# A change to a kernel

A Trainium2 kernel in raw Bass. Each change is traced through the code before it is run; then its result is given, and at the end why.

## The inputs

From the reference program:

~~~python
kernel_name = 'mk_vit_tower_cls_d4_tok_img768_r4_af86bf'
~~~

The reference program's inputs, by name, type and shape:

~~~text
x: float32 [64, 64, 64, 3]
cls_tok: float32 [1, 1, 192]
L0_tok_W: float32 [768, 192]
L0_tok_b: float32 [192]
L0_tok_pos_emb: float32 [16, 192]
L0_attn_qkv_w: float32 [576, 192]
L0_attn_qkv_b: float32 [576]
L0_attn_proj_w: float32 [192, 192]
L0_attn_proj_b: float32 [192]
L0_attn_q_norm_w: float32 [16]
L0_attn_k_norm_w: float32 [16]
L0_ffn_norm1_w: float32 [192]
L0_ffn_w_qkv: float32 [192, 1152]
L0_ffn_w_out: float32 [768, 192]
L0_ffn_norm2_w: float32 [192]
L0_ffn_w_router: float32 [192, 16]
L0_ffn_w_gate_up: float32 [16, 192, 768]
L0_ffn_w_down: float32 [16, 384, 192]
L1_attn_A_real: float32 [192, 64]
L1_attn_A_imag: float32 [192, 64]
L1_attn_B_mat: float32 [192, 64]
L1_attn_C_mat: float32 [192, 64]
L1_attn_log_delta: float32 [192]
L1_ffn_w1: float32 [768, 192]
L1_ffn_b1: float32 [768]
L1_ffn_alpha_w1: float32 [768]
L1_ffn_alpha_a1: float32 [192]
L1_ffn_w2: float32 [192, 768]
L1_ffn_b2: float32 [192]
L1_ffn_alpha_w2: float32 [192]
L1_ffn_alpha_a2: float32 [768]
L2_attn_qkv_w: float32 [576, 192]
L2_attn_qkv_b: float32 [576]
L2_attn_qkv_B: float32 [576, 192]
L2_attn_proj_w: float32 [192, 192]
L2_attn_proj_b: float32 [192]
L2_attn_proj_B: float32 [192, 192]
L2_ffn_moe0_W1: float32 [192, 768]
L2_ffn_moe0_b1: float32 [768]
L2_ffn_moe0_W2: float32 [768, 192]
L2_ffn_moe0_b2: float32 [192]
L2_ffn_A1_W: float32 [5, 192, 768]
L2_ffn_A1_b: float32 [5, 768]
L2_ffn_A2_W: float32 [5, 768, 192]
L2_ffn_A2_b: float32 [5, 192]
L2_ffn_G_W: float32 [6, 192, 2]
L2_ffn_mids: int32 [64]
L3_attn_sp_w: float32 [16, 192]
L3_attn_sp_b: float32 [16]
L3_attn_in_w: float32 [576, 192]
L3_attn_in_b: float32 [576]
L3_attn_out_w: float32 [192, 192]
L3_attn_out_b: float32 [192]
L3_attn_qw: float32 []
L3_ffn_Wg: float32 [192, 4]
L3_ffn_bg: float32 [4]
L3_ffn_W1: float32 [4, 192, 768]
L3_ffn_b1: float32 [4, 768]
L3_ffn_W2: float32 [4, 768, 192]
L3_ffn_b2: float32 [4, 192]
~~~

## The kernel

This version passes the check below. Parts that the changes do not touch are left out, as marked.

~~~python
from contextlib import ExitStack
import numpy as np
import concourse.bass as bass
from concourse import mybir
from concourse.alu_op_type import AluOpType as ALU
F32 = mybir.dt.float32
BF16 = mybir.dt.bfloat16
I32 = mybir.dt.int32
U32 = mybir.dt.uint32
ACT = mybir.ActivationFunctionType
AX_X = mybir.AxisListType.X
B = 64
NP = 16
N = NP + 1
T = B * N
D = 192
# ... lines 17 to 34 left out
KVH = 3
WD = 64
# ... lines 37 to 39 left out
NE = 16
EF = 384
NX = 4
MOE_TILES = (2 * T + NE * 127) // 128
TOP1_TILES = (T + NX * 127) // 128
MASKED = -1e30
class Env:
    def __init__(self, nc, ctx):
        self.nc, self.ctx, self.of_stage = nc, ctx, []
    def sb(self, name, shape, dt=F32):
        return self.ctx.enter_context(self.nc.sbuf_tensor(name, shape, dt))
    def keep_sem(self, name):
        return self.ctx.enter_context(self.nc.semaphore(name))
    def sem(self, name):
        self.of_stage.append(self.nc.alloc_semaphore(name))
        return self.of_stage[-1]
    def idle_products(self, n, bank):
        for _ in range(n):
# ... lines 58 to 68 left out
    def __init__(self, env, name, x, done, counts, var_banks=(1,) * NC):
        self.env, self.x, self.done, self.counts, self.var_banks = env, x, done, counts, var_banks
# ... lines 71 to 85 left out
        nc, env = self.env.nc, self.env
# ... lines 87 to 90 left out
        nc, env = self.env.nc, self.env
# ... lines 92 to 95 left out
        nc, env = self.env.nc, self.env
# ... lines 97 to 101 left out
        nc, env = self.env.nc, self.env
# ... lines 103 to 109 left out
        nc, env = self.env.nc, self.env
# ... lines 111 to 117 left out
        nc, env = self.env.nc, self.env
# ... lines 119 to 121 left out
    def overlapped(self, first, second, engine, start, stop=NC, begun=False):
# ... lines 123 to 128 left out
class Weights:
    def __init__(self, env, region, name, dram):
        self.env, self.region, self.name, self.dram = env, region, name, dram
        self.allocate()
    def sb(self, n, shape, dt=F32):
        return self.region.enter_context(self.env.nc.sbuf_tensor(f"{self.name}_{n}", shape, dt))
    def sem(self, n):
        return self.env.keep_sem(f"{self.name}_{n}")
class NarrowWeights(Weights):
    def allocate(self):
        self.wqkv, self.wo = self.sb("wqkv", [HD, 2, 3 * D]), self.sb("wo", [HD, 2, D])
        self.w_in, self.wo_in = self.sem("w_in"), self.sem("wo_in")
# ... lines 141 to 144 left out
    def load(self, sp):
        sp.dma_start(self.wqkv[:], self.dram["wqkv"]).then_inc(self.w_in, 16)
        sp.dma_start(self.wo[:], self.dram["wo"]).then_inc(self.wo_in, 16)
        if "wsp" in self.dram:
            sp.dma_start(self.wsp[:], self.dram["wsp"]).then_inc(self.wo_in, 16)
            sp.dma_start(self.gate[:, 0:1], self.dram["qw"].broadcast_to([128, 1])).then_inc(self.gate_in, 16)
class WideWeights(Weights):
    def allocate(self):
        self.wq, self.wk = self.sb("wq", [HD, 2, QH * WD]), self.sb("wk", [HD, 2, KVH * 2 * WD])
        self.wv, self.wo = self.sb("wv", [HD, 2, KVH * WD]), self.sb("wo", [128, QH // 2, D])
        self.w_in = self.sem("w_in")
    def load(self, sp):
        for n, w in (("wq", self.wq), ("wk", self.wk), ("wv", self.wv), ("wo", self.wo)):
            sp.dma_start(w[:], self.dram[n]).then_inc(self.w_in, 16)
class QuantisedWeights(Weights):
    def allocate(self):
        NF = FF // 128
        self.w1, self.w2 = self.sb("w1", [HD, 2, FF]), self.sb("w2", [128, NF, D])
        self.rows = self.sb("rows", [(FF + D) // HD, HD])
# ... lines 164 to 168 left out
        self.w_in, self.rows_in, self.m_in, self.inverse_in = (self.sem(n) for n in ("w_in", "rows_in", "m_in", "inverse_in"))
        self.inverse_dram = self.env.nc.dram_tensor(self.name + "_inverse", (FF + D,), F32).ap()
    def load(self, sp):
        d = self.dram
        sp.dma_start(self.rows[0:FF // HD], d["aw1"].rearrange("o (p f) -> (o p) f", f=HD)).then_inc(self.rows_in, 16)
        sp.dma_start(self.rows[FF // HD:], d["aw2"].rearrange("o (p f) -> (o p) f", f=HD)).then_inc(self.rows_in, 16)
        sp.dma_start(self.w1[:], d["w1"]).then_inc(self.w_in, 16)
        sp.dma_start(self.w2[:], d["w2"]).then_inc(self.w_in, 16)
        sp.dma_start(self.m1r[:], d["aa1"].broadcast_to([128, D])).then_inc(self.m_in, 16)
        sp.dma_start(self.m2r[:], d["aa2"].broadcast_to([128, FF])).then_inc(self.m_in, 16)
class ClassWeights(Weights):
    def allocate(self):
        self.w1, self.w2 = self.sb("w1", [HD, 6, 2, FF]), self.sb("w2", [128, 6, FF // 128, D])
        self.gw = self.sb("gw", [HD, 2, NCLS, 2])
        self.gw_in, self.w_in = self.sem("gw_in"), [self.sem(f"w{i}_in") for i in range(6)]
    def load(self, sp):
        sp.dma_start(self.gw[:], self.dram["gw"]).then_inc(self.gw_in, 16)
        for i in range(6):
            w1d = self.dram["p1"] if i == 0 else self.dram["e1"][i - 1]
            w2d = self.dram["p2"] if i == 0 else self.dram["e2"][i - 1]
            sp.dma_start(self.w1[:, i], w1d.rearrange("(a p) f -> p a f", p=HD)).then_inc(self.w_in[i], 16)
            sp.dma_start(self.w2[:, i], w2d.rearrange("(j p) f -> p j f", p=128)).then_inc(self.w_in[i], 16)
class RouterWeights(Weights):
    def allocate(self):
        E = self.dram["wr"].shape[2]
        self.wr, self.small_in = self.sb("wr", [HD, 2, E]), self.sem("small_in")
        if "bg" in self.dram:
            self.bg, self.b2 = self.sb("bg", [128, E]), self.sb("b2", [128, E, D])
    def load(self, sp):
        sp.dma_start(self.wr[:], self.dram["wr"]).then_inc(self.small_in, 16)
        if "bg" in self.dram:
            sp.dma_start(self.bg[:], self.dram["bg"].broadcast_to(self.bg.shape)).then_inc(self.small_in, 16)
            sp.dma_start(self.b2[:], self.dram["b2"].broadcast_to(self.b2.shape)).then_inc(self.small_in, 16)
class ExpertWeights(Weights):
    def allocate(self):
        up, down = self.dram["up"], self.dram["down"]
        self.E, rows = up.shape[0], up.shape[1]
# ... lines 206 to 213 stand in the diff
    link(V.tensor_tensor(out_re, a_re, b_re, ALU.mult))
    link(V.tensor_tensor(tmp, a_im, b_im, ALU.mult))
    link(V.tensor_tensor(out_re, out_re, tmp, ALU.subtract))
# ... lines 217 to 219 left out
class Response:
    def __init__(self, env, region, dram):
        nc = env.nc
        def sb(n, shape):
            return region.enter_context(nc.sbuf_tensor("response_" + n, shape, F32))
        self.env, self.prm_dram = env, dram["prm"]
# ... lines 226 to 245 left out
        V = nc.vector
# ... lines 247 to 249 left out
        def link(ins):
            steps[0] += 1
            ins.then_inc(self.dve_step, 1)
            dve.wait_ge(self.dve_step, steps[0])
# ... lines 254 to 283 left out
    def on_pool(self, pool, part):
        V, t, y, z, tw, sq, prm = self.env.nc.gpsimd, self.t, self.y, self.z, self.tw, self.sq, self.prm
        def link(ins):
            self.steps += 1
            ins.then_inc(self.pool_step, 1)
            pool.wait_ge(self.pool_step, self.steps)
# ... lines 290 to 316 left out
        for i, at, n in ((), ((0, 2, 1), (0, 3, 1), (1, 4, 2), (1, 6, 2), (2, 8, 4), (2, 12, 4), (3, 16, 1)))[part]:
# ... lines 318 to 322 left out
        if part == 1:
            pool.sem_inc(self.ready, 1)
    def sum_up(self, dve):
        dve.wait_ge(self.ready, 1)
        self.env.nc.vector.reduce_sum(self.env.taps[:], self.y[:], AX_X)
def stage_tokens(env, patches, w, pos, response, ahead=()):
    nc = env.nc
    with ExitStack() as ctx:
# ... lines 331 to 337 stand in the diff
        eps_ready = env.sem("eps_ready")
        ln = Norm(env, "tok_ln", env.x, placed, [2 * (c + 1) for c in range(NC)])
        block = ctx.enter_context(nc.Block())
        @block.sync
        def _(sp):
            sp.dma_start(ws[:], w).then_inc(w_in, 16)
# ... lines 344 to 354 stand in the diff
            act.dma_start(env.vec[:], env.vec_dram).then_inc(env.vec_in, 16)
            act.dma_start(posb[:], pos).then_inc(pos_in, 16)
            act.dma_start(response.prm[:], response.prm_dram).then_inc(response.prm_in, 16)
            act.dma_start(env.con[:], env.con_dram).then_inc(env.con_in, 16)
            act.wait_ge(env.vec_in, 16)
            c3 = cols(env, "cls")[0:HD, :]
            nc.scalar.activation(env.h4[:, :, :, 0], c3[:, :, None].broadcast_to([HD, 2, B]), ACT.Copy).then_inc(cls_in, 1)
            response.on_scalar(act)
            act.preload_act_table_set("natural_log_exp_and_others")
            act.wait_ge(eps_ready, 1)
# ... lines 365 to 371 stand in the diff
        @block.tensor
        def _(pe):
            pe.wait_ge(w_in, 16)
# ... lines 375 to 414 left out
def stage_narrow_attention(env, name, weights, rms=False, quantum=False, response=None, ahead=()):
    nc = env.nc
    x, ps = env.x, env.ps
    HP = HN + 1 if quantum else HN
    keys_on_vector = rms or quantum
    with ExitStack() as ctx:
        def sb(n, shape, dt=F32):
            return ctx.enter_context(nc.sbuf_tensor(name + "_" + n, shape, dt))
        def sem(n):
            return env.sem(name + "_" + n)
        wqkv, wo, w_in, wo_in = weights.wqkv, weights.wo, weights.w_in, weights.wo_in
# ... lines 426 to 463 left out
        maxed, shifted, expd, summed, inverted = (sem(n) for n in ("maxed", "shifted", "expd", "summed", "inverted"))
# ... lines 465 to 984 left out
    def __init__(self, env, name, src, dst, w, bank, ready_src=None, per_chunk=1):
        self.bank = env.ps[bank]
        self.env, self.src, self.dst, self.w, self.ready_src, self.per_chunk = env, src, dst, w, ready_src, per_chunk
# ... lines 988 to 993 left out
        nc, env = self.env.nc, self.env
# ... lines 995 to 1000 left out
        nc, env = self.env.nc, self.env
# ... lines 1002 to 1008 left out
        nc, env = self.env.nc, self.env
# ... lines 1010 to 1021 left out
def stage_wide_attention(env, name, weights, ahead=()):
    nc = env.nc
    x, x2, ps = env.x, env.x2, env.ps
    JQ = QH // 2
    R = JQ * N
    KC = KVH * N
    KS = KVH * SLOT
    TQK = JQ + KVH
    NT = TQK + 2
    RB = 4
    with ExitStack() as ctx:
        def sb(n, shape, dt=F32):
            return ctx.enter_context(nc.sbuf_tensor(name + "_" + n, shape, dt))
        def sem(n):
            return env.sem(name + "_" + n)
        wq, wk, wv, wo, w_in = weights.wq, weights.wk, weights.wv, weights.wo, weights.w_in
# ... lines 1038 to 1056 left out
        scored, masked, maxed, shifted, expd, summed, inverted, normed = (
# ... lines 1058 to 1070 left out
        def _(pe):
            def project(c, t):
# ... lines 1073 to 1082 left out
                if t < TQK:
                    w, at, rows = (wq, 128 * t, 128) if t < JQ else (wk, 128 * (t - JQ), 128)
                else:
                    w, at, rows = (wv, 0, 2 * WD) if t == TQK else (wv, 2 * WD, WD)
# ... lines 1087 to 1274 left out
        def _(dve):
            def swap(c, t):
# ... lines 1277 to 1279 left out
                if c == 0:
                    dve.wait_ge(swapped, r + 1)
                    nc.vector.tensor_tensor(raw[:, r % RB].rearrange("p (i n) -> p i n", n=N),
                                            ps[2 + t % 2][:, 0:CW].rearrange("p (i n) -> p i n", n=N),
                                            env.cos[:, None, :].broadcast_to([128, IC, N]), ALU.mult).then_inc(cos_done, 1)
# ... lines 1285 to 1295 left out
            def shift(g):
# ... lines 1297 to 1300 left out
                nc.vector.tensor_tensor(s[:], sc, env.causal[:, None, None, :].broadcast_to([R, 2, GI, KC]), ALU.add).then_inc(masked, 1)
                dve.wait_ge(masked, g + 1)
                nc.vector.reduce_max(mx[:], s[:], AX_X).then_inc(maxed, 1)
                dve.wait_ge(maxed, g + 1)
                nc.vector.tensor_tensor(s[:], s[:], mx[:, :, :, None].broadcast_to([R, 2, GI, KC]), ALU.subtract).then_inc(shifted, 1)
            def normalise(g):
                dve.wait_ge(expd, g + 1)
                nc.vector.reduce_sum(sm[:], s[:], AX_X).then_inc(summed, 1)
                dve.wait_ge(summed, g + 1)
                nc.vector.reciprocal(sm[:], sm[:]).then_inc(inverted, 1)
# ... lines 1311 to 1355 left out
def stage_routed_ffn(env, name, router, experts, src, E, K, TL, norm_out, load_experts=False):
    nc = env.nc
    ps = env.ps
    top2 = K == 2
    RT = 128
    NR = -(-T // RT)
    LAST = T - (NR - 1) * RT
# ... lines 1363 to 1366 left out
    KU = [HD if top2 else HD + 1, HD]
    assert TL * RT >= T * K + E * (RT - 1) - RT + 1 and TL % 2 == 0
    with ExitStack() as ctx:
        def sb(n, shape, dt=F32):
            return ctx.enter_context(nc.sbuf_tensor(name + "_" + n, shape, dt))
        def sem(n):
# ... lines 1373 to 1398 stand in the diff
            sem(n) for n in ("zeroed", "prefix_ready", "rank_ready", "slots_ready", "tiles_ready"))
        xt_ready, xt_moved, scattered = sem("xt_ready"), sem("xt_moved"), sem("scattered")
        w_ready = sem("w_ready")
# ... lines 1402 to 1408 stand in the diff
        norm_at = {}
        for c in range(NC if norm_out else 0):
# ... lines 1411 to 1413 left out
        block = ctx.enter_context(nc.Block())
        def rows(t):
            return LAST if t == NR - 1 else RT
        def wait(eng, s, value):
            if not isinstance(value, int) or value > 0:
                eng.wait_ge(s, value)
        def tiles_loop(eng, body):
            for i in range(2):
                body(i, i, 2)
            with eng.Fori(1, TL // 2 - 2) as it:
                for u in range(2):
                    body(it * 2 + u, u, 2)
            for i in range(TL - 4, TL):
                body(i, i % 2, min(2, TL - 1 - i))
        def i_half(i, p):
# ... lines 1429 to 1439 stand in the diff
            for t in range(NR):
                for a in range(2):
                    last = nc.tensor.matmul(ps[7][0:rows(t), t * E:(t + 1) * E], src[:, a, t * RT:t * RT + rows(t)], wr[:, a], start=a == 0, stop=a == 1)
# ... lines 1443 to 1452 left out
            nc.tensor.matmul(ps[6][:, NR * E:(NR + 1) * E], env.ones, before[:, NR], start=True, stop=True).then_inc(rank_ready, 1)
            def turn_x(i, p):
                pe.wait_ge(x_in[p], i_half(i, p) * 16 + 16)
                wait(pe, x_moved, i)
# ... lines 1457 to 1461 left out
            def up(i, p):
                e = expert(i)
                pe.wait_ge(w_ready, e + 1)
                pe.wait_ge(x_moved, i + 1)
                for u in range(2):
                    if top2:
                        wait(pe, hid_ready if u else acted, i - 1)
                    else:
                        wait(pe, acted, i * 2 + (u - 3))
# ... lines 1471 to 1475 left out
            def turn_hidden(i, p):
                for f in range(HF):
# ... lines 1478 to 1482 left out
                    wait(pe, h_moved, n - 1)
# ... lines 1484 to 1487 left out
            def down(i, p):
                e = expert(i)
                pe.wait_ge(h_moved, i * HF + HF)
                wait(pe, y_moved, i)
                for j in range(NH):
                    last = nc.tensor.matmul(ps[7][:, 0:D], hidt[:, p, j], wd[:, bass.ds(e, 1), j, :].rearrange("p e f -> p (e f)"),
                                            start=j == 0, stop=j == NH - 1)
                last.then_inc(down_ready, 1)
            def norm_steps(t):
# ... lines 1497 to 1503 stand in the diff
            turn_x(0, 0)
            turn_x(1, 1)
            up(0, 0)
            def body(i, p, ahead):
                if ahead >= 1:
                    up(i + 1, 1 - p)
                turn_hidden(i, p)
                if ahead >= 2:
                    turn_x(i + 2, p)
                if not isinstance(i, int) or i >= 1:
                    down(i - 1, 1 - p)
            tiles_loop(pe, body)
            down(TL - 1, 1)
            for t in range(NR):
# ... lines 1518 to 1524 stand in the diff
                    last = nc.tensor.transpose(ps[2 + t % 4][0:HD, a * RT:a * RT + rows(t)], yb[0][0:rows(t), t, a * HD:(a + 1) * HD],
                                               env.ident[0:rows(t), 0:rows(t)])
# ... lines 1527 to 1531 left out
        def _(act):
            for b in range(-(-NR // 2)):
# ... lines 1534 to 1544 stand in the diff
                wait(act, up_ready, i * 2 - 2)
                nc.scalar.activation(xf[0:HD, p].rearrange("p a r -> p (a r)"), ps[0][0:HD, 0:2 * RT], ACT.Copy).then_inc(x_moved, 1)
                if more:
                    load_x(i + 2, p)
            def nonlinear(i, p):
                for u in range(1 if top2 else 2):
                    act.wait_ge(up_ready, i * 2 + (u + 1))
                    if top2:
                        wait(act, hid_ready, i - 1)
                        nc.scalar.activation(gs[:, p], ps[2 + 2 * p][:, 0:BW], ACT.Silu).then_inc(acted, 1)
                    else:
                        wait(act, h_turned, i * HF - HF)
                        nc.scalar.activation(hid[:, p, u * BW:(u + 1) * BW], ps[2 + 2 * p + u][:, 0:BW], ACT.Gelu).then_inc(acted, 1)
            def move_hidden(i, p):
                for f in range(HF):
                    act.wait_ge(h_turned, i * HF + (f + 1))
                    wait(act, down_ready, i - 1)
                    nc.scalar.activation(hidt[:, p, 3 * f:3 * f + 3].rearrange("p j r -> p (j r)"),
                                         ps[(1, 6)[(p * HF + f) % 2]][:, 0:BW], ACT.Copy).then_inc(h_moved, 1)
            act.wait_ge(scattered, 16 * K * NR)
# ... lines 1565 to 1569 left out
            def body(i, p, ahead):
                if ahead >= 1:
                    nonlinear(i + 1, 1 - p)
                move_hidden(i, p)
                if ahead >= 2:
                    move_x(i + 2, p, not isinstance(i, int) or i + 4 < TL)
# ... lines 1576 to 1580 left out
        def _(pool):
            pool.memset(lg[:], 0.0).then_inc(zeroed, 1)
            if not top2:
                pool.wait_ge(zeroed, 1)
# ... lines 1585 to 1607 stand in the diff
            steps = [0]
            def link(ins):
                steps[0] += 1
                ins.then_inc(chain, 1)
# ... lines 1612 to 1626 stand in the diff
                logits = ps[7][0:n, lo * E:hi * E].rearrange("p (t e) -> p t e", e=E)
                if top2:
                    last = V.tensor_copy(lg[0:n, lo:hi], logits)
                else:
                    last = V.tensor_tensor(lg[0:n, lo:hi], logits, bg[0:n, None, :].broadcast_to([n, hi - lo, E]), ALU.add)
            link(last)
            link(V.reduce_max(r0[:], lg[:], AX_X))
            valid = env.valid[:, :, None].broadcast_to([RT, NR, E])
            if top2:
                V.tensor_tensor(pr[:], lg[:], over(r0), ALU.subtract).then_inc(exp_in, 1)
                dve.wait_ge(exp_out, 1)
                link(V.reduce_sum(r0[:], pr[:], AX_X))
                link(V.reciprocal(r0[:], r0[:]))
                link(V.tensor_tensor(pr[:], pr[:], over(r0), ALU.mult))
# ... lines 1641 to 1701 stand in the diff
                wait(dve, h_turned, i - 1)
                V.tensor_tensor(hid[:, p], ps[3 + 2 * p][:, 0:BW], gs[:, p], ALU.mult).then_inc(hid_ready, 1)
            def move_y(i, p):
                dve.wait_ge(down_ready, i + 1)
                wait(dve, y_out[p], i_half(i, p) * 16)
                if top2:
                    V.tensor_copy(ys[:, p], ps[7][:, 0:D]).then_inc(y_moved, 1)
# ... lines 1709 to 1714 stand in the diff
                if top2 and ahead >= 1:
# ... lines 1716 to 1721 stand in the diff
                dve.wait_ge(out_turned, t + 1)
                hc = env.h[:, :, t * RT:t * RT + rows(t)]
                V.tensor_tensor(hc, hc, ps[2 + t % 4][0:HD, 0:2 * RT].rearrange("p (a r) -> p a r", a=2)[:, :, 0:rows(t)], ALU.add)\
                    .then_inc(added, 1)
            def norm_steps(t):
                for part, c in sorted(norm_at.get(t, [])):
                    (ln.centre, ln.scale)[part](dve, c)
# ... lines 1729 to 1737 stand in the diff
                norm_steps(t - 1)
            add(NR - 1)
            norm_steps(NR - 1)
# ... lines 1741 to 1743 left out
def stage_convolution(env, name, quant, ahead=()):
    nc = env.nc
    x, ps = env.x, env.ps
# ... lines 1747 to 1750 left out
    with ExitStack() as ctx:
        def sb(n, shape, dt=F32):
            return ctx.enter_context(nc.sbuf_tensor(name + "_" + n, shape, dt))
        def sem(n):
            return env.sem(name + "_" + n)
# ... lines 1756 to 1765 left out
        def _(sp):
            quant.load(sp)
            sp.wait_ge(inverted, 1)
            sp.dma_start(quant.inverse_dram.rearrange("(p f) -> p f", f=HD), quant.rows[:]).then_inc(inverse_out, 16)
# ... lines 1770 to 1792 left out
        def _(act):
            for n, (a, j) in enumerate(work):
                nc.scalar.activation(diag[:, n], env.ident[0:HD, 0:HD], ACT.Copy, scale=env.taps[:, a, j:j + 1]).then_inc(diag_ready, 1)
            ln.overlapped(ln.square, ln.rstd, act, 0)
        @block.gpsimd
        def _(pool):
            pool.wait_ge(quant.w_in, 32)
# ... lines 1800 to 1804 left out
        def _(dve):
            V = nc.vector
            dve.wait_ge(quant.rows_in, 32)
            V.reciprocal(quant.rows[:], quant.rows[:]).then_inc(inverted, 1)
# ... lines 1809 to 1827 left out
            def link(ins):
                steps[0] += 1
                ins.then_inc(mean_step, 1)
                dve.wait_ge(mean_step, steps[0])
# ... lines 1832 to 1853 left out
def stage_quantised_ffn(env, name, weights):
    nc = env.nc
    x, ps = env.x, env.ps
    NF = FF // 128
    with ExitStack() as ctx:
        def sb(n, shape, dt=F32):
            return ctx.enter_context(nc.sbuf_tensor(name + "_" + n, shape, dt))
        def sem(n):
            return env.sem(name + "_" + n)
# ... lines 1863 to 1971 left out
def stage_class_ffn(env, name, weights, ahead=()):
    nc = env.nc
    x, ps = env.x, env.ps
# ... lines 1975 to 1981 left out
    with ExitStack() as ctx:
        def sb(n, shape, dt=F32):
            return ctx.enter_context(nc.sbuf_tensor(name + "_" + n, shape, dt))
        def sem(n):
            return env.sem(name + "_" + n)
        w1, w2, gw, gw_in, w_in = weights.w1, weights.w2, weights.gw, weights.gw_in, weights.w_in
# ... lines 1988 to 2062 left out
        def _(act):
            act.wait_ge(gw_in, 16)
            nc.scalar.activation(gwx[:].rearrange("p a n g d -> p (a n g) d"),
                                 gw[:].rearrange("p a n g -> p (a n g)")[:, :, None].broadcast_to([HD, 4 * NCLS, HD]), ACT.Copy).then_inc(gw_spread, 1)
# ... lines 2067 to 2071 left out
            nc.scalar.activation(z1[:].rearrange("p n b -> p (n b)"), ps[1][0:HD, 0:XW], ACT.Copy).then_inc(z1_moved, 1)
# ... lines 2073 to 2087 left out
        def _(dve):
            V = nc.vector
            for s in range(NPS):
# ... lines 2091 to 2095 left out
                if s == 0:
                    dve.wait_ge(z1_moved, 1)
                    z0 = ps[0][0:HD, 0:XW].rearrange("p (n b) -> p n b", b=B)
                    V.tensor_tensor(gate[:, 0], z0, z1[:], ALU.is_gt).then_inc(gates_ready, 1)
# ... lines 2100 to 2125 left out
def tiles(v):
    return np.ascontiguousarray(np.asarray(v).reshape(-1, 128).T)
COLS = {}
def slots(v):
# ... lines 2130 to 2132 left out
def pack_columns(parts):
    out, at = [], 0
# ... lines 2135 to 2143 left out
def constants():
# ... lines 2145 to 2155 left out
    cos = np.tile(np.cos(angle), (2, 1)).astype(np.float32)
    sin = np.tile(np.sin(angle) * np.where(d % 2, 1, -1)[:, None], (2, 1)).astype(np.float32)
    causal = np.full((128, KVH * N), MASKED, np.float32)
    r = np.arange(QH // 2 * N)
    kc = np.arange(KVH * N)
    seen = ((r[:, None] // N) // (QH // KVH // 2) == kc[None] // N) & (kc[None] % N <= r[:, None] % N)
    causal[:len(r)][seen] = 0.0
    ones = np.ones((128, 128), np.float32)
    earlier = np.triu(np.ones((128, 128), np.float32), 1)
# ... lines 2165 to 2174 stand in the diff
    with ctx:
        env = Env(nc, ctx)
        env.h = env.sb("h", [HD, 2, T])
        env.h4 = env.h[:, :, :].rearrange("p a (b n) -> p a b n", n=N)
        env.x = env.sb("x", [HD, 2, T])
        env.x2 = env.sb("x2", [HD, 2, T])
        env.taps = env.sb("taps", [HD, 2, N])
        env.sq = env.sb("ln_sq", [HD, 2, 2, CW])
        env.rs = env.sb("ln_rs", [HD, 2, CW])
        env.ln_eps = env.sb("ln_eps", [128, 1])
        env.rms_eps = env.sb("rms_eps", [128, 1])
        env.vec = env.sb("vec", [128, d["vec"].shape[1]])
        env.vec_dram = d["vec"]
        env.vec_in = env.keep_sem("vec_in")
        env.con = env.sb("con", [128, con_n])
        env.con_dram = d["con"]
        env.con_in = env.keep_sem("con_in")
        def con(name, rows):
            a, n = con_at[name]
            return env.con[0:rows, a:a + n]
        env.mean_w, env.head_mask, env.head_mean, env.ident = con("mean_w", HD), con("head_mask", HD), con("head_mean", HD), con("ident", 128)
# ... lines 2196 to 2203 stand in the diff
        env.ps = [env.psall[:, i, :] for i in range(8)]
        def of(name):
            return {n[len(name) + 1:]: ap for n, ap in d.items() if n.startswith(name + "_")}
        moe_router = RouterWeights(env, ctx, "moe_router", of("moe"))
# ... lines 2208 to 2216 left out
        with ExitStack() as region:
            experts = ExpertWeights(env, region, "moe", of("moe"))
            stage_routed_ffn(env, "moe", moe_router, experts, env.x2, NE, 2, MOE_TILES, norm_out=True, load_experts=True)
            env.end_stage()
        with ExitStack() as region:
# ... lines 2222 to 2234 left out
            with ExitStack() as inner:
                f3_router = RouterWeights(env, inner, "f3_router", of("f3"))
                f3 = ExpertWeights(env, inner, "f3", of("f3"))
# ... lines 2238 to 2247 left out
def prepare(inp):
# ... lines 2249 to 2298 left out
    at, con_at = 0, {}
# ... lines 2300 to 2316 left out
~~~

## The check

Each version is built for the chip and then run in the instruction-level simulator with its race detector on. The run must end, and the outputs must be finite and agree with the reference within bounds. A version can fail by a data race, a semaphore race, a deadlock, NaN or inf, wrong values, a read of memory that it has not written, or a refusal by the build. The simulator fills memory that was never written with NaN and refuses most reads of bytes that still belong to an earlier tile. The race detector takes semaphore waits and drains, with what follows from them, as order. Queue order serves between TensorE's matmuls and transposes, except in the row-tile case below; on another engine it does not order a compute instruction's write after an earlier compute instruction's read, whatever the distance. It also counts as data races, when nothing orders them, two engines on one PSUM bank and 32-partition quadrant, reads included; two matmuls from different row tiles of one tiling mode into one bank and quadrant; and two Pool instructions in which different Q7 cores both read or both write the same 16 partitions, the cores being counted from each operand's start partition. A wait on an engine's compute instruction covers its earlier compute instructions. Most reads of SBUF or PSUM bytes last written under another tensor's name are refused, padding included.

## Change 1, to the kernel above

~~~diff
--- before.py
+++ after.py
@@ -206,8 +206,8 @@
         self.wu = self.sb("wu", [rows, self.E, 2, up.shape[3]])
         self.wd = self.sb("wd", [128, self.E, down.shape[1] // 128, D])
         self.w_in = [self.sem(f"w{e}_in") for e in range(self.E)]
-    def load(self, sp):
-        for e in range(self.E):
+    def load(self, sp, some=None):
+        for e in some or range(self.E):
             sp.dma_start(self.wu[:, e], self.dram["up"][e]).then_inc(self.w_in[e], 16)
             sp.dma_start(self.wd[:, e], self.dram["down"][e].rearrange("(j p) f -> p j f", p=128)).then_inc(self.w_in[e], 16)
 def complex_product(link, V, out_re, out_im, a_re, a_im, b_re, b_im, tmp):
@@ -331,7 +331,7 @@
         px = ctx.enter_context(nc.sbuf_tensor("patch_px", [128, NC, KP, IC * NP], F32))
         ws = ctx.enter_context(nc.sbuf_tensor("patch_w", [128, KP, D], F32))
         posb = ctx.enter_context(nc.sbuf_tensor("patch_pos", [HD, 2, NP], F32))
-        zero = ctx.enter_context(nc.sbuf_tensor("slots_zeros", [128, D], F32))
+        zero = ctx.enter_context(nc.sbuf_tensor("slots_zeros", [128, D + 1], F32))
         w_in, pos_in, zero_ready = env.sem("tok_w_in"), env.sem("tok_pos_in"), env.sem("zero_ready")
         px_in = [env.sem(f"tok_px{c}_in") for c in range(NC)]
         posb_ready, embedded, cls_in, placed = (env.sem("tok_" + n) for n in ("posb_ready", "embedded", "cls_placed", "placed"))
@@ -344,11 +344,12 @@
             for c in range(NC):
                 sp.dma_start(px[:, c], patches[c]).then_inc(px_in[c], 16)
             sp.wait_ge(zero_ready, 1)
-            sp.dma_start(env.x_slots.rearrange("(t p) f -> p t f", p=128), zero[:, None, :].broadcast_to([128, MOE_TILES, D]))\
-                .then_inc(env.slots_zero, 16)
+            for slots, tiles in ((env.x_slots["moe"], MOE_TILES), (env.x_slots["f3"], TOP1_TILES)):
+                sp.dma_start(slots.rearrange("(t p) f -> p t f", p=128), zero[:, None, :].broadcast_to([128, tiles, D + 1]))\
+                    .then_inc(env.slots_zero, 16)
             for weights in ahead:
                 weights.load(sp)
-            sp.wait_ge(env.slots_zero, 16)
+            sp.wait_ge(env.slots_zero, 32)
         @block.scalar
         def _(act):
             act.preload_act_table_set("natural_log_exp_and_others")
@@ -365,7 +366,8 @@
             ln.overlapped(ln.square, ln.rstd, act, 0)
         @block.gpsimd
         def _(pool):
-            pool.memset(zero[:], 0.0).then_inc(zero_ready, 1)
+            pool.memset(zero[:, 0:D], 0.0)
+            pool.memset(zero[:, D:D + 1], 2.0 * T).then_inc(zero_ready, 1)
             pool.memset(env.ln_eps[:], LN_EPS)
             pool.memset(env.rms_eps[:], RMS_EPS).then_inc(eps_ready, 1)
             response.on_pool(pool, 0)
@@ -1373,26 +1375,28 @@
             return env.sem(name + "_" + n)
         wr, wu, wd = router.wr, experts.wu, experts.wd
         chosen = sb("chosen", [RT, NR, E])
-        lg, pr, t0, t1, t2, t3 = (sb(n, [RT, NR, E]) for n in ("lg", "pr", "t0", "t1", "t2", "t3"))
+        lg, pr, t1, t2 = (sb(n, [RT, NR, E]) for n in ("lg", "pr", "t1", "t2"))
+        picked, place = sb("picked", [RT, K, NR, E]), sb("place", [RT, K, NR, E])
         before = sb("before", [RT, NR + 1, E])
-        r0, r1 = sb("r0", [RT, NR]), sb("r1", [RT, NR])
+        r0, r2 = sb("r0", [RT, NR]), sb("r2", [RT, K, NR])
         cnt = sb("cnt", [RT, 4, E])
         tile_cmp, tile_sum, tile_expert = sb("tile_cmp", [1, TL, E]), sb("tile_sum", [1, TL]), sb("tile_expert", [1, TL], I32)
         slot = sb("slot", [RT, K, NR], U32)
-        share = sb("share", [RT, 2, NR])
-        xtok = sb("xtok", [RT, NR, D])
-        xs = sb("xs", [RT, 2, D])
+        xtok = sb("xtok", [RT, K, NR, D + 1])
+        xs = sb("xs", [RT, 2, D + 1])
+        back = sb("back", [RT, TL], U32)
         xf = sb("xf", [KU[0], 2, 2, RT])
         hid = sb("hid", [RT, 2, FN])
         hidt = sb("hidt", [128, 2, NH, RT])
         ys = sb("ys", [RT, 2, D])
-        yb = [xtok] + [sb("yb", [RT, NR, D]) for _ in range(K - 1)]
+        yb = [xtok[:, k, :, 0:D] for k in range(K)]
         if top2:
-            top8 = sb("top8", [RT, NR, 8])
+            share = sb("share", [RT, 2, NR])
+            top8, at8, at = sb("top8", [RT, NR, 8]), sb("at8", [RT, NR, 8], U32), sb("at", [RT, K, NR])
             gs = sb("gs", [RT, 2, BW])
         else:
             bg, b2 = router.bg, router.b2
-        x_slots, y_slots = env.x_slots, env.y_slots
+        x_slots, y_rows = env.x_slots[name], env.y_rows
         small_in, w_in = router.small_in, experts.w_in
         routed, exp_in, exp_out, chain = (sem(n) for n in ("routed", "logits_shifted", "logits_exp", "router_steps"))
         zeroed, prefix_ready, rank_ready, slots_ready, tiles_ready = (
@@ -1402,7 +1406,8 @@
         x_in, y_out = [sem("x0_in"), sem("x1_in")], [sem("y0_out"), sem("y1_out")]
         x_turned, x_moved, up_ready, acted, hid_ready, h_turned, h_moved, down_ready, y_moved = (
             sem(n) for n in ("x_turned", "x_moved", "up_ready", "acted", "hid_ready", "hid_turned", "hid_moved", "down_ready", "y_moved"))
-        y_back = [sem(f"y{t}_back") for t in range(NR)]
+        y_back = [sem(f"y{b}_back") for b in range(-(-NR // 2))]
+        numbered, row_taken = sem("numbered"), sem("row_taken")
         summed, weighed, out_turned, added = sem("share_summed"), sem("weighed"), sem("out_turned"), sem("added")
         ones_ready = sem("ones_ready")
         ln = Norm(env, name + "_ln", env.x, added, [-(-(c + 1) * CW // RT) for c in range(NC)])
@@ -1429,11 +1434,29 @@
             return i // 2 if isinstance(i, int) else (i - p) // 2
         @block.sync
         def _(sp):
+            FIRST = 8
             if load_experts:
-                experts.load(sp)
-            for e in range(E):
+                experts.load(sp, range(FIRST))
+            for e in range(min(E, FIRST)):
                 sp.wait_ge(w_in[e], 32)
                 sp.sem_inc(w_ready, 1)
+            if load_experts:
+                for p in range(2):
+                    sp.wait_ge(x_in[p], 16)
+                experts.load(sp, range(FIRST, E))
+            for e in range(FIRST, E):
+                sp.wait_ge(w_in[e], 32)
+                sp.sem_inc(w_ready, 1)
+            for p in range(2):
+                sp.wait_ge(y_out[p], 16 * (TL // 2))
+            for b in range(-(-NR // 2)):
+                for k in range(K):
+                    t, n = 2 * b, min(2, NR - 2 * b)
+                    if rows(t) == RT:
+                        sp.dma_start(yb[k][:, t:t + n], y_rows[k * T + t * RT:k * T + (t + n) * RT, :].rearrange("(t p) d -> p t d", p=RT))\
+                            .then_inc(y_back[b], 16)
+                    else:
+                        sp.dma_start(yb[k][0:LAST, t], y_rows[k * T + t * RT:k * T + T, :]).then_inc(y_back[b], 16)
         @block.tensor
         def _(pe):
             pe.wait_ge(small_in, 16 if top2 else 48)
@@ -1497,7 +1520,7 @@
                 for part, c in sorted(norm_at.get(t, [])):
                     (ln.mean, ln.var)[part](pe, c)
             pe.wait_ge(tiles_ready, 1)
-            pe.wait_ge(xt_moved, -(-NR // 2))
+            pe.wait_ge(xt_moved, K * -(-NR // 2))
             pe.wait_ge(slots_ready, 1)
             if not top2:
                 pe.wait_ge(ones_ready, 1)
@@ -1518,7 +1541,7 @@
                 if top2:
                     pe.wait_ge(weighed, t + 1)
                 else:
-                    pe.wait_ge(y_back[t], 16)
+                    pe.wait_ge(y_back[t // 2], 16)
                 if t >= 4:
                     pe.wait_ge(added, t - 3)
                 for a in range(2):
@@ -1534,11 +1557,14 @@
                 act.wait_ge(xt_ready, b + 1)
                 n = rows(2 * b)
                 w = min(2, NR - 2 * b)
-                nc.scalar.activation(xtok[0:n, 2 * b:2 * b + w].rearrange("p t d -> p (t d)"), ps[1 + b][0:n, 0:w * D], ACT.Copy).then_inc(xt_moved, 1)
+                for k in range(K):
+                    nc.scalar.activation(xtok[0:n, k, 2 * b:2 * b + w, 0:D], ps[1 + b][0:n, 0:w * D].rearrange("p (t d) -> p t d", d=D), ACT.Copy)\
+                        .then_inc(xt_moved, 1)
             if top2:
                 act.wait_ge(exp_in, 1)
                 nc.scalar.activation(pr[:], pr[:], ACT.Exp).then_inc(exp_out, 1)
             def load_x(i, p):
+                wait(act, row_taken, i - 1)
                 act.dma_start(xs[:, p], x_slots[bass.ds(i * RT, RT), :]).then_inc(x_in[p], 16)
             def move_x(i, p, more):
                 act.wait_ge(x_turned, i + 1)
@@ -1585,23 +1611,20 @@
                 pool.memset(xf[HD:HD + 1], 1.0).then_inc(ones_ready, 1)
                 pool.wait_ge(ones_ready, 1)
             pool.memset(before[:, 0], 0.0).then_inc(zeroed, 1)
-            pool.wait_ge(env.slots_zero, 16)
+            pool.tensor_copy(xtok[:, :, :, D], env.row_no[:, 0:K * NR].rearrange("p (k t) -> p k t", k=K)).then_inc(numbered, 1)
+            pool.wait_ge(env.slots_zero, 32)
             pool.wait_ge(slots_ready, 1)
-            pool.wait_ge(xt_moved, -(-NR // 2))
+            pool.wait_ge(xt_moved, K * -(-NR // 2))
+            pool.wait_ge(numbered, 1)
             for t in range(NR):
                 for k in range(K):
                     nc.gpsimd.indirect_dma_start(x_slots, bass.IndirectOffsetOnAxis(ap=slot[0:rows(t), k, t:t + 1], axis=0),
-                                                 xtok[0:rows(t), t], None).then_inc(scattered, 16)
-            def body(i, p, ahead):
+                                                 xtok[0:rows(t), k, t], None).then_inc(scattered, 16)
+            for i in range(TL):
+                pool.wait_ge(row_taken, i + 1)
                 pool.wait_ge(y_moved, i + 1)
-                pool.dma_start(y_slots[bass.ds(i * RT, RT), :], ys[:, p]).then_inc(y_out[p], 16)
-            tiles_loop(pool, body)
-            for p in range(2):
-                pool.wait_ge(y_out[p], 16 * (TL // 2))
-            for t in range(NR):
-                for k in range(K):
-                    nc.gpsimd.indirect_dma_start(yb[k][0:rows(t), t], None, y_slots,
-                                                 bass.IndirectOffsetOnAxis(ap=slot[0:rows(t), k, t:t + 1], axis=0)).then_inc(y_back[t], 16)
+                nc.gpsimd.indirect_dma_start(y_rows, bass.IndirectOffsetOnAxis(ap=back[:, i:i + 1], axis=0), ys[:, i % 2], None)\
+                    .then_inc(y_out[i % 2], 16)
         @block.vector
         def _(dve):
             V = nc.vector
@@ -1612,15 +1635,8 @@
                 dve.wait_ge(chain, steps[0])
             def over(v):
                 return v[:, :, None].broadcast_to([RT, NR, E])
-            def running(a, free, width):
-                sh = 1
-                while sh < width:
-                    b = free[0]
-                    V.tensor_copy(b[..., 0:sh], a[..., 0:sh])
-                    link(V.tensor_tensor(b[..., sh:], a[..., sh:], a[..., 0:width - sh], ALU.add))
-                    a, free = b, free[1:] + free[:1]
-                    sh *= 2
-                return a
+            def flat(v):
+                return v[:].rearrange("p t e -> p (t e)")
             dve.wait_ge(zeroed, 2)
             dve.wait_ge(routed, 1)
             for lo, hi, n in ((0, NR - 1, RT), (NR - 1, NR, LAST)):
@@ -1641,61 +1657,53 @@
                 for t in range(NR):
                     last = V.max(top8[:, t], pr[:, t])
                 link(last)
-                second = top8[:, :, 1:2].broadcast_to([RT, NR, E])
-                V.tensor_tensor(t0[:], pr[:], second, ALU.is_gt)
-                link(V.tensor_tensor(t1[:], pr[:], second, ALU.is_equal))
-                link(V.reduce_sum(r1[:], t0[:], AX_X))
-                link(V.tensor_scalar(r1[:], r1[:], -1.0, 2.0, ALU.mult, ALU.add))
-                a = running(t1, [t2, t3], E)
-                link(V.tensor_tensor(a[:], a[:], over(r1), ALU.is_le))
-                link(V.tensor_tensor(a[:], a[:], t1[:], ALU.mult))
-                link(V.tensor_tensor(a[:], a[:], t0[:], ALU.add))
+                for t in range(NR):
+                    last = V.max_index(at8[:, t], top8[:, t], pr[:, t])
+                link(last)
+                link(V.tensor_copy(at[:], at8[:, :, 0:K].rearrange("p t k -> p k t")))
+                for k in range(K):
+                    last = V.tensor_tensor(picked[:, k], over(at[:, k]), env.expert_no[:, None, :].broadcast_to([RT, NR, E]), ALU.is_equal)
+                link(last)
+                link(V.tensor_tensor(t2[:], picked[:, 0], picked[:, 1], ALU.add))
+                link(V.tensor_tensor(chosen[:], t2[:], valid, ALU.mult))
             else:
                 link(V.tensor_tensor(t1[:], lg[:], over(r0), ALU.is_equal))
-                a = running(t1, [t2, t3], E)
-                link(V.tensor_scalar(a[:], a[:], 1.0, None, ALU.is_le))
-                link(V.tensor_tensor(a[:], a[:], t1[:], ALU.mult))
-            link(V.tensor_tensor(chosen[:], a[:], valid, ALU.mult))
-            for t in range(NR):
-                link(V.tensor_tensor(before[:, t + 1], before[:, t], chosen[:, t], ALU.add))
+                link(V.tensor_tensor_scan(flat(t2), env.same_expert, flat(t1), 0.0, ALU.mult, ALU.add))
+                link(V.tensor_scalar(t2[:], t2[:], 1.0, None, ALU.is_le))
+                link(V.tensor_tensor(picked[:, 0], t2[:], t1[:], ALU.mult))
+                link(V.tensor_tensor(chosen[:], picked[:, 0], valid, ALU.mult))
+            link(V.tensor_copy(t1[:].rearrange("p t e -> p (t e)").rearrange("p (e t) -> p t e", t=NR), chosen[:]))
+            link(V.tensor_tensor_scan(flat(t2), env.same_tile[:, 0:NR * E], flat(t1), 0.0, ALU.mult, ALU.add))
+            link(V.tensor_copy(before[:, 1:NR + 1], flat(t2).rearrange("p (e t) -> p t e", t=NR)))
             dve.sem_inc(prefix_ready, 1)
             if top2:
-                a = running(chosen, [t1, t2], E)
-                free = t1 if a is t2 else t2
-                link(V.tensor_scalar(a[:], a[:], 1.0, None, ALU.is_equal))
-                link(V.tensor_tensor(free[:], a[:], chosen[:], ALU.mult))
-                link(V.tensor_tensor(a[:], chosen[:], free[:], ALU.subtract))
-                choice = [free, a]
-                for k in range(2):
-                    link(V.tensor_tensor(t3[:], pr[:], choice[k][:], ALU.mult))
-                    link(V.reduce_sum(share[:, k], t3[:], AX_X))
-            else:
-                choice = [chosen]
+                link(V.tensor_copy(share[:], top8[:, :, 0:2].rearrange("p t k -> p k t")))
+                link(V.tensor_tensor(r0[:], share[:, 0], share[:, 1], ALU.add))
+                link(V.tensor_scalar(r0[:], r0[:], 1e-30, None, ALU.max))
+                link(V.reciprocal(r0[:], r0[:]))
+                link(V.tensor_tensor(share[:], share[:], r0[:, None, :].broadcast_to([RT, 2, NR]), ALU.mult))
             dve.wait_ge(rank_ready, 1)
             link(V.tensor_scalar(cnt[:, 0], ps[6][:, NR * E:(NR + 1) * E], 1.0 / RT, (RT - 1.0) / RT - 0.5 + 0.5 / RT, ALU.mult, ALU.add))
             link(V.tensor_scalar(cnt[:, 0], cnt[:, 0], ROUND, ROUND, ALU.add, ALU.subtract))
-            upto = running(cnt[:, 0], [cnt[:, 1], cnt[:, 2]], E)
+            link(V.tensor_tensor_scan(cnt[:, 1], env.ones[:, 0:E], cnt[:, 0], 0.0, ALU.mult, ALU.add))
+            upto = cnt[:, 1]
             link(V.tensor_tensor(cnt[:, 3], upto, cnt[:, 0], ALU.subtract))
             link(V.tensor_scalar(cnt[:, 3], cnt[:, 3], float(RT), None, ALU.mult))
             link(V.tensor_tensor(lg[:], ps[6][:, 0:NR * E].rearrange("p (t e) -> p t e", e=E), cnt[:, 3:4].broadcast_to([RT, NR, E]), ALU.add))
             for k in range(K):
-                link(V.tensor_tensor(t3[:], lg[:], choice[k][:], ALU.mult))
-                link(V.reduce_sum(r0[:], t3[:], AX_X))
-                link(V.tensor_copy(slot[:, k], r0[:]))
+                last = V.tensor_tensor(place[:, k], lg[:], picked[:, k], ALU.mult)
+            link(last)
+            link(V.reduce_sum(r2[:], place[:], AX_X))
+            link(V.tensor_copy(slot[:], r2[:]))
             dve.sem_inc(slots_ready, 1)
             link(V.tensor_tensor(tile_cmp[:], upto[0:1, None, :].broadcast_to([1, TL, E]),
                                  env.tile_no[:, 0:TL, None].broadcast_to([1, TL, E]), ALU.is_le))
             link(V.reduce_sum(tile_sum[:], tile_cmp[:], AX_X))
             link(V.tensor_scalar(tile_expert[:], tile_sum[:], E - 1.0, None, ALU.min))
             dve.sem_inc(tiles_ready, 1)
-            if top2:
-                V.tensor_tensor(r0[:], share[:, 0], share[:, 1], ALU.add).then_inc(summed, 1)
-                dve.wait_ge(summed, 1)
-                link(V.tensor_scalar(r0[:], r0[:], 1e-30, None, ALU.max))
-                V.reciprocal(r0[:], r0[:]).then_inc(summed, 1)
-                dve.wait_ge(summed, 2)
-                V.tensor_tensor(share[:], share[:], r0[:, None, :].broadcast_to([RT, 2, NR]), ALU.mult).then_inc(summed, 1)
-                dve.wait_ge(summed, 3)
+            def take_row(i, p):
+                dve.wait_ge(x_in[p], i_half(i, p) * 16 + 16)
+                V.tensor_copy(back[:, bass.ds(i, 1)], xs[:, p, D:D + 1]).then_inc(row_taken, 1)
             def gate(i, p):
                 dve.wait_ge(acted, i + 1)
                 dve.wait_ge(up_ready, i * 2 + 2)
@@ -1709,6 +1717,8 @@
                 else:
                     e = dve.value_load(tile_expert[0:1, bass.ds(i, 1)], min_val=0, max_val=E - 1)
                     V.tensor_tensor(ys[:, p], ps[7][:, 0:D], b2[:, bass.ds(e, 1), :].rearrange("p e f -> p (e f)"), ALU.add).then_inc(y_moved, 1)
+            take_row(0, 0)
+            take_row(1, 1)
             if top2:
                 gate(0, 0)
             def body(i, p, ahead):
@@ -1716,6 +1726,8 @@
                     gate(i + 1, 1 - p)
                 if not isinstance(i, int) or i >= 1:
                     move_y(i - 1, 1 - p)
+                if ahead >= 2:
+                    take_row(i + 2, p)
             tiles_loop(dve, body)
             move_y(TL - 1, 1)
             def add(t):
@@ -1729,9 +1741,9 @@
             for t in range(NR):
                 if top2:
                     n = rows(t)
-                    dve.wait_ge(y_back[t], 32)
+                    dve.wait_ge(y_back[t // 2], 32)
                     V.tensor_scalar(yb[0][0:n, t], yb[0][0:n, t], share[0:n, 0, t:t + 1], None, ALU.mult).then_inc(summed, 1)
-                    dve.wait_ge(summed, 4 + t)
+                    dve.wait_ge(summed, t + 1)
                     V.scalar_tensor_tensor(yb[0][0:n, t], yb[1][0:n, t], share[0:n, 1, t:t + 1], yb[0][0:n, t], ALU.mult, ALU.add).then_inc(weighed, 1)
                 if t >= 1:
                     add(t - 1)
@@ -2165,10 +2177,15 @@
     valid = np.ones((128, -(-T // 128)), np.float32)
     valid[T % 128 or 128:, -1] = 0
     tile_no = np.tile(np.arange(MOE_TILES, dtype=np.float32), (128, 1))
+    NR = -(-T // 128)
+    row_no = (np.arange(128)[:, None] + np.arange(2 * NR)[None] % NR * 128 + np.arange(2 * NR)[None] // NR * T).astype(np.float32)
+    expert_no = np.tile(np.arange(NE, dtype=np.float32), (128, 1))
+    same_tile = np.tile((np.arange(NE * NR) % NR != 0).astype(np.float32), (128, 1))
+    same_expert = np.tile((np.arange(NX * NR) % NX != 0).astype(np.float32), (128, 1))
     image_mask = (np.arange(128)[:, None] // SLOT == np.arange(4)[None]).astype(np.float32)
     conj = np.where(np.arange(128) % SLOT < QB, 1, -1).astype(np.float32)[:, None]
     slot_sum = ((np.arange(128)[:, None] // SLOT == np.arange(128)[None] // SLOT) & (np.arange(128)[:, None] % SLOT < 2 * QB)).astype(np.float32)
-    return [("earlier", earlier), ("valid", valid), ("tile_no", tile_no), ("ones", ones), ("image_mask", image_mask), ("conj", conj), ("slot_sum", slot_sum), ("cos", cos), ("sin", sin), ("causal", causal),
+    return [("earlier", earlier), ("valid", valid), ("tile_no", tile_no), ("row_no", row_no), ("expert_no", expert_no), ("same_tile", same_tile), ("same_expert", same_expert), ("ones", ones), ("image_mask", image_mask), ("conj", conj), ("slot_sum", slot_sum), ("cos", cos), ("sin", sin), ("causal", causal),
             ("mean_w", mean_w), ("head_mask", head_mask), ("head_mean", head_mean), ("ident", ident)]
 def build(nc, d, out, con_at, con_n):
     ctx = ExitStack()
@@ -2196,8 +2213,11 @@
         env.ones, env.image_mask, env.conj = con("ones", 128), con("image_mask", 128), con("conj", 128)
         env.slot_sum = con("slot_sum", 128)
         env.earlier, env.valid, env.tile_no = con("earlier", 128), con("valid", 128), con("tile_no", 1)
-        env.x_slots = nc.dram_tensor("x_slots", (MOE_TILES * 128, D), F32).ap()
-        env.y_slots = nc.dram_tensor("y_slots", (MOE_TILES * 128, D), F32).ap()
+        env.row_no, env.expert_no = con("row_no", 128), con("expert_no", 128)
+        env.same_tile, env.same_expert = con("same_tile", 128), con("same_expert", 128)
+        env.x_slots = {"moe": nc.dram_tensor("moe_x_slots", (MOE_TILES * 128, D + 1), F32).ap(),
+                       "f3": nc.dram_tensor("f3_x_slots", (TOP1_TILES * 128, D + 1), F32).ap()}
+        env.y_rows = nc.dram_tensor("y_rows", (2 * T + 1, D), F32).ap()
         env.slots_zero = env.keep_sem("slots_zero")
         env.cos, env.sin, env.causal = con("cos", 128), con("sin", 128), con("causal", QH // 2 * N)
         env.psall = ctx.enter_context(nc.psum_tensor("banks", [128, 8, 512], F32))
~~~

### Trace

1. Hunks in order.
- `ExpertWeights.load` takes a subset `some`.
- `zero` grows to D+1 columns. Two DMAs fill the `moe` and `f3` slot tensors, and `slots_zero` reaches 32.
- Two Pool memsets fill `zero`; column D holds 2T.
- Routed stage buffers: `picked`, `place`, `r2`, `back`, `at8`, `at`. `xtok` becomes [128, K, NR, D+1], `xs` becomes [128, 2, D+1], and `yb` becomes views of `xtok`.
- `y_back` has one semaphore per pair of tiles; `numbered` and `row_taken` are new.
- Sync loads experts 0-7, waits `x_in`, loads 8-15, then waits `y_out` and reads `y_rows`.
- PE and Pool wait `xt_moved` at K*5. Activation copies K times, and `load_x` waits `row_taken`.
- Pool numbers the rows, scatters D+1 columns, and scatters each output tile through `back`.
- Vector: `max_index`, scans, `take_row`, and new `summed` counts.
- Constants: `row_no`, `expert_no`, `same_tile`, `same_expert`. DRAM: two slot tensors and `y_rows` of 2T+1 rows.

2. Sizes: T = 1088, NR = 9, LAST = 64, MOE_TILES = 4208//128 = 32, TOP1_TILES = 1596//128 = 12. `some or range(self.E)` receives `range(8)` and `range(8, 16)`, both non-empty. With E = 4 no partial load occurs and `range(8, 4)` is empty.

3. Zero fill. `pool.memset(zero[:, 0:D], 0.0)` has no increment, but the next memset's `zero_ready` covers it. Both start at partition 0 and write disjoint columns, so no Q7 cores are crossed. Both DMAs add 16, and both printed waits ask for 32, the full total, so no partial count is relied on. The local names `slots` and `tiles` live only inside the sync function.

4. Numbering. `row_no` column j at partition p is p + (j % 9)*128 + (j // 9)*1088: k=0, t=0 gives p; k=1, t=8, p=63 gives 2175. Partitions 64-127 of t=8 are never scattered, since `0:rows(t)` stops at 64. Pool writes column D of `xtok` while Activation writes columns 0:D, so the bytes are disjoint. Pool waits `numbered` and `xt_moved` 10 (5 in f3) before scattering, and Activation emits K increments for each of five b. The copy's operands are SBUF and start at partition 0; the xf memset at partition 96 is already waited on through `ones_ready`.

5. Choice, top 2. Is `max_index` given the right shapes? `at8` is U32 with 8 entries per tile, `top8` has 8, and `pr[:, t]` has 16 values. The preceding `link(last)` completes all nine maxima. Column k of `at8`, converted to float, equals one entry of `expert_no`; each `picked[:, k]` is one-hot. Invalid partitions hold ties, but `valid` masks them from `chosen` and they are not scattered. `share` takes top values divided by their sum, as before.

6. Scans. State is `same * state + value`. `same_tile` is zero where index % 9 == 0, matching layout (e t); the 144 columns cover E=16 and the first 36 cover E=4. `before[:, t+1]` is the inclusive sum over tiles. `same_expert` restarts every four entries, matching flat (t e) for f3. `t2 <= 1` times `t1` keeps the first tied maximum. The count scan with `env.ones[:, 0:E]` gives cumulative tiles. Each dependent step is linked. Two-input operands start in quadrant 0, so the different-quadrant hazard of the Trainium skill's Vector engine page does not arise.

7. Slots. `place[:, k] = lg * picked[:, k]`, summed over E to `r2` [128, K, 9], then copied to `slot` as U32. All reads of `ps[6]` come after `rank_ready`, and PE waits `slots_ready` before its loop. That closes both the value and bank questions.

8. Could holding experts 8-15 deadlock? Sync waits `x_in[0]` and `x_in[1]` at 16. Those loads need `scattered`, which needs routing and token copies, none of which reads expert weights. The loads occur before any tile needs `w_ready`. A tile of expert 12 waits for 13, which sync later supplies. A second load into x_in[p] is issued only after the first completed and its row was taken, so the wait at 16 stands for the first.

9. `row_taken` cycle. `take_row(0)` and `take_row(1)` run before the Vector loop. `load_x(2)` waits 1 and `load_x(3)` waits 2. In a middle trip i=10, Activation reaches `load_x(14)`, waiting 13, so `take_row(12)`. Vector runs it after `move_y(9)`, which needs `down(9)` in PE body 10. That follows `turn_x(12)`, whose load was issued in trip 8 after `take_row(10)`; its x_moved need is tile 11's, moved in trip 9. Activation has already done nonlinear(11) and move_hidden(10). No edge returns. At the end trips 28 and 29 take rows 30 and 31, and trips 30 and 31 take none; 32 increments result.

10. Output scatter. Pool waits `row_taken` i+1 and `y_moved` i+1, so `back[:, i]` and `ys[:, i % 2]` are written. `move_y(i)` waits DMA i-2 before overwriting, and each `y_out` ends at 16*16 = 256 (96 in f3). Index 2176 is the last of 2177 rows, hence in bounds.

11. Do padding rows collide? Every unused slot targets row 2176. Within one DMA duplicates occur; the Trainium skill's DMA page says one duplicate's data lands. Nothing reads row 2176, so its value is harmless. DMA i and i-1 can both be in flight and both write it, however: `y_moved` i+1 implies only DMA i-2 finished. Whether the detector resolves data-dependent rows is not shown. A whole-tensor footprint would also make the unordered token scatters overlap, so only a per-row treatment separates the cases. This is an open risk.

12. Read-back. Sync waits all `y_out`, then b=0..3 read two tiles and b=4 reads 64 rows. K DMAs give 32 or 16 on `y_back[b]`, matching `t // 2` waits. Overwriting `xtok` follows completed scatters through `scattered`, the x loads and the outputs. All real rows of `y_rows` are written once. `summed` now begins at zero, so `t + 1` is exact.

13. Space. `picked`/`place` less `t0`/`t3` add 1152 bytes, constants 856, `back`/`at8`/`at` and row padding about 600. That is near 2.6 KB; hidden allocations prevent a total, and growth is small.

14. Forecast: a pass is likelier. The riskiest new access is the repeated write to row 2176, which is never read; its printed ordering stays incomplete, leaving a possible data race. The riskiest reuse, `ys` and `xs`, is closed by `wait(dve, y_out[p], i_half(i, p) * 16)` and `wait(act, row_taken, i - 1)`.

Verdict before the run: it passes the check (chance of passing: 69 in 100).

### Result

The version failed with a data race.

~~~text
RaceCondition: Single-core race (core 0)
WRITE(y_rows) without proper synchronization with prior op WRITE(y_rows) that updates moe_y1_out to 16, but this WRITE only waited on moe_y1_out >= 0 since its last clear or decrement (4 increments before that are not counted). Both are SDMA packets (numbered per (queue, engine) ring, over the whole run, in the order their producers registered them): prior is packets on SWDGE queue 0 (qPoolDynamic) engines 6,7,8,9,10,11,12,13,14,15 (#19 on engine 0); current is packets on SWDGE queue 0 (qPoolDynamic) engines 8,9,10,11,12,13,14,15 (#20 on engine 0): the two DMAs spray these bytes over their eng [cut]
Prior Instruction I-4537 :  PL DMACopy out=[dt.float32@y_rows_set:[[192, 2177], [1, 192]]] in=[dt.float32@moe_ys_set+192:[[384, 128], [1, 192]], dt.uint32@moe_back_set+1:[[32, 128], [1, 1]], R[Pool_last_index_4535]] queue=qPoolDynamic mode=Copy oob_is_err=True cce_op=AluOpType.bypass single_packet=False ant_dge_precooked=False  update:S[moe_y1_out]+=16
Current Instruction I-4542 :  PL DMACopy out=[dt.float32@y_rows_set:[[192, 2177], [1, 192]]] in=[dt.float32@moe_ys_set:[[384, 128], [1, 192]], dt.uint32@moe_back_set+2:[[32, 128], [1, 1]], R[Pool_last_index_4540]] queue=qPoolDynamic mode=Copy oob_is_err=True cce_op=AluOpType.bypass single_packet=False ant_dge_precooked=False  update:S[moe_y0_out]+=16
~~~

## Trying a fix

Step 11 found this: the prior write is tile 1's scatter (`moe_y1_out`, 16) and the current one tile 2's (`moe_y0_out`), both reaching row 2176. Pool needs DMA i-1's completion before issuing DMA i; the present `>= 0` concerns `moe_y1_out`.

~~~diff
--- before.py
+++ after.py
@@ -1623,4 +1623,6 @@
             for i in range(TL):
                 pool.wait_ge(row_taken, i + 1)
+                if i:
+                    pool.wait_ge(y_out[(i - 1) % 2], 16 * ((i + 1) // 2))
                 pool.wait_ge(y_moved, i + 1)
                 nc.gpsimd.indirect_dma_start(y_rows, bass.IndirectOffsetOnAxis(ap=back[:, i:i + 1], axis=0), ys[:, i % 2], None)\
~~~

Each scatter now follows its predecessor's full count: tile 2 waits `y_out[1]` at 16, tile 3 waits `y_out[0]` at 32. Pool issues the next increment of that semaphore only later, so the count is exact, and no cycle arises because the awaited DMA is already issued. No space is added. Repeated rows inside one DMA remain, but are never read. The untested read-back and the f3 stage are the main remaining risk. Chance of passing: 83 in 100.

The patched version passed the check.

The run confirms that ordering each output scatter after its predecessor ends the race, and that the read-back and the `f3` stage pass; the patched version was not run on a chip. The wait cures the fault with more order than needed: it also orders the real rows, which are disjoint, and gives up the overlap of consecutive scatters. Different dump rows for tiles whose scatters can be in flight together would avoid that. `zero` is broadcast to every tile and `y_rows` has one spare row, so the fill or `take_row`, and the size of `y_rows`, would have to change.

## Why change 1 failed

Two DMAs that write the same bytes need something that orders them, such as a wait on the earlier one's completion: by the Trainium skill's DMA page, one queue does not order them, and nothing does across engines. Before the change each tile wrote its own rows, `y_slots[bass.ds(i * RT, RT), :]`, so two could be in flight safely.

On a chip the results would not suffer: read-back stops at row 2175. Only the checker objects.

The trace in hindsight. Step 11 found the exact place and the missing order: "DMA i and i-1 can both be in flight and both write it". It then left open "Whether the detector resolves data-dependent rows is not shown", and step 14 turned that into a forecast of a pass.

The printed code settled the question. The kernel before the change already issued its token scatters into `x_slots` back to back, with only `.then_inc(scattered, 16)` and no wait between them, and it passed. A whole-tensor footprint would have failed it, so the check goes by the rows actually written. The patched version bears this out: its token scatters are still unordered, and it passes.

Step 11 also weighed the harmlessness of an unread row. That answers wrong values, not a race between two writes, and the check counts the latter. The semaphore counts in step 10 hold; they guard the reuse of `ys`, two tiles apart, and not a row that neighbouring tiles share.

To carry over. When two DMAs write one row, such as a shared dump row for padding, check that the later one waits on the earlier one's completion, or give DMAs that can be in flight together different rows. That nobody reads the row does not excuse two unordered writes in this check.
